# A change to a kernel

A Trainium2 kernel in Tile. Each change is traced through the code before it is run; then its result is given, and at the end why.

## The inputs

From the reference program:

~~~python
kernel_name = 'mk_conv_seq_d2_conv_nhwc96_6575f0'
~~~

The reference program's inputs, by name, type and shape:

~~~text
x: float32 [4, 128, 96, 96]
L0_conv_g_w: float32 [64, 128]
L0_conv_g_b: float32 [64]
L0_conv_theta_w: float32 [64, 128]
L0_conv_theta_b: float32 [64]
L0_conv_phi_w: float32 [64, 128]
L0_conv_phi_b: float32 [64]
L0_conv_W_w: float32 [128, 64]
L0_conv_W_b: float32 [128]
L0_conv_bn_gamma: float32 [128]
L0_conv_bn_beta: float32 [128]
L0_conv_bn_mean: float32 [128]
L0_conv_bn_var: float32 [128]
L1_conv_g_w: float32 [64, 128]
L1_conv_g_b: float32 [64]
L1_conv_theta_w: float32 [64, 128]
L1_conv_theta_b: float32 [64]
L1_conv_phi_w: float32 [64, 128]
L1_conv_phi_b: float32 [64]
L1_conv_W_w: float32 [128, 64]
L1_conv_W_b: float32 [128]
L1_conv_bn_gamma: float32 [128]
L1_conv_bn_beta: float32 [128]
L1_conv_bn_mean: float32 [128]
L1_conv_bn_var: float32 [128]
~~~

## The kernel

This version passes the check below. Parts that the changes do not touch are left out, as marked.

~~~python
from contextlib import ExitStack
import concourse.bass as bass
import concourse.tile as tile
from concourse import mybir
from concourse.bass import ts
from concourse.masks import make_identity
from concourse._compat import with_exitstack
F32 = mybir.dt.float32
I32 = mybir.dt.int32
AF = mybir.ActivationFunctionType
ALU = mybir.AluOpType
AX = mybir.AxisListType
PSUM = bass.MemoryType.PSUM
P = 128
B, C, CI, H, W = 4, 128, 64, 96, 96
HW = H * W
NK = (H // 2) * (W // 2)
QT = 512
NQ = HW // QT
KT = 128
NKT = NK // KT
GT = 6
CC = 4 * W
MC = 384
NMC = NK // MC
BN_EPS = 1e-5
PARAMS = ["g_w", "g_b", "theta_w", "theta_b", "phi_w", "phi_b", "W_w", "W_b",
          "bn_gamma", "bn_beta", "bn_mean", "bn_var"]
PT = 2 * QT
NP = HW // PT
KB = 2
NB = NKT // KB
FIRST = 7
NU = 4
UB = 3
UN = 4 * W
UK = UN // 4
TB = NKT // 2
STEPS = (8, 9, 11, 12, 14, 17, 20, 23)
THETAS = 6
ALONE = (1, 10)
LOADS = (4, 12)
STORE = 3
DRAIN = 15
FOLDS = (8, 9, 11, 12, 15), (17, 18, 20, 21, 24)
HALVES = (11, 1)
SOON = 8
NORM, PROJECT = (1, 11), (3, 13)
PREPARE = (1, 4, 10)
SQ = 32
EXPS = 5
WARM = (5, 3)
CYCLE = 2 * NB
ORDER = ((0, 0), (1, 0), (0, 1), (2, 0), (1, 1), (3, 0), (2, 1), (3, 1))
SHIFT = 35.0
SUM_MIN, SUM_MAX = 1e-20, 1e30
@with_exitstack
def shifted_blocks(ctx: ExitStack, tc: tile.TileContext, x: bass.AP, layers, out: bass.AP, flag):
    nc = tc.nc
    const = ctx.enter_context(tc.tile_pool(name="const", bufs=1))
    prep = ctx.enter_context(tc.tile_pool(name="prep", bufs=1))
    xp = ctx.enter_context(tc.tile_pool(name="xp", bufs=3))
    kvp = ctx.enter_context(tc.tile_pool(name="kvp", bufs=2))
    work = ctx.enter_context(tc.tile_pool(name="work", bufs=2))
    rowp = ctx.enter_context(
        tc.tile_pool(name="rowp", bufs=2, space=bass.MemoryType.DRAM)
    )
    ps_sc = ctx.enter_context(tc.tile_pool(name="ps_sc", bufs=2, space=PSUM))
    ps_av = ctx.enter_context(tc.tile_pool(name="ps_av", bufs=1, space=PSUM))
    ps_misc = ctx.enter_context(tc.tile_pool(name="ps_misc", bufs=2, space=PSUM))
# ... lines 71 to 73 left out
    ident = const.tile([P, P], F32, name="ident")
    make_identity(nc, ident)
    eps = const.tile([P, 1], F32, name="eps")
    nc.vector.memset(eps, BN_EPS)
    nshift = const.tile([P, 1], F32, name="nshift")
    nc.vector.memset(nshift, -SHIFT)
    ones = const.tile([P, CI], F32, name="ones")
    nc.vector.memset(ones, 1.0)
    notes = const.tile([P, len(ORDER) * NP + 1, 2], F32, name="notes")
    nc.vector.memset(notes, 0.0)
    stage = const.tile([P, NK], F32, name="stage")
    pooled = const.tile([P, 2, UB * UK], F32, name="pooled")
    sums = [const.tile([P, 2, UN], F32, name=f"sums_{i}") for i in range(2)]
    parts = const.tile([P, SQ], F32, name="parts")
    nc.vector.memset(parts, 1.0)
    limits = const.tile([P, 2], F32, name="limits")
    for i, limit in enumerate((SUM_MAX, 1.0 / SUM_MIN)):
        nc.vector.memset(limits[:, i : i + 1], limit)
    def new_x(b):
        return xp.tile([C, HW], F32, tag="x", name=f"x_{b}")
    def load_part(b, xt, i, n):
        src = x[b].rearrange("c h w -> c (h w)")
        nc.sync.dma_start(out=xt[:, ts(i, HW // n)], in_=src[:, ts(i, HW // n)])
    def load_x(b, n=6):
        xt = new_x(b)
        for i in range(n):
            load_part(b, xt, i, n)
        return xt
    def as_row(src):
        return src.rearrange("(o c) -> o c", o=1)
    def transposed(src, rows, cols, name, ps=None):
        if ps is None:
            ps = ps_misc.tile([P, QT], F32, tag="misc", name=f"{name}_ps")
        nc.tensor.transpose(ps[:cols, :rows], src, ident[:rows, :rows])
        t = const.tile([cols, rows], F32, name=name)
        nc.vector.tensor_copy(t, ps[:cols, :rows])
        return t
    def turned(dst, src):
        squares = [(i, j) for i in range(src.shape[0] // SQ) for j in range(src.shape[1] // SQ)]
        def step(some):
            for i, j in some:
                nc.vector.transpose(dst[ts(j, SQ), ts(i, SQ)], src[ts(i, SQ), ts(j, SQ)])
        return [lambda n=n: step(squares[n : n + 4]) for n in range(0, len(squares), 4)]
    class Layer:
        def __init__(self, l, p):
            self.l, self.p, self.col = l, p, {}
        def load_gphi(self, engines):
            self.gphi_nat = prep.tile([2 * CI, C], F32, tag="gphi_nat", name=f"gphi_nat_{self.l}")
            for i, key in enumerate(("g", "phi")):
                engines[i].dma_start(out=self.gphi_nat[ts(i, CI), :], in_=self.p[f"{key}_w"])
        def load_theta(self, engine):
            self.theta_nat = prep.tile([CI, C], F32, tag="theta_nat", name=f"theta_nat_{self.l}")
            engine.dma_start(out=self.theta_nat, in_=self.p["theta_w"])
        def load_W(self, engine):
            self.W_nat = prep.tile([C, CI], F32, tag="W_nat", name=f"W_nat_{self.l}")
            engine.dma_start(out=self.W_nat, in_=self.p["W_w"])
            self.g_b = prep.tile([C, CI], F32, tag="g_b", name=f"g_b_{self.l}")
            engine.dma_start(out=self.g_b, in_=self.p["g_b"].partition_broadcast(C))
        def make_std(self):
            self.std = prep.tile([C, 1], F32, name=f"std_{self.l}")
            nc.scalar.activation(self.std, self.col["bn_var"], AF.Sqrt, bias=eps)
        def make_gphi(self):
            self.gphi = transposed(self.gphi_nat, 2 * CI, C, f"gphiT_{self.l}")
        def make_theta(self, ps=None):
            self.theta = transposed(self.theta_nat, CI, C, f"thetaT_{self.l}", ps=ps)
        def make_scale(self):
            nc.vector.reciprocal(self.inv, self.std)
            nc.vector.tensor_mul(self.inv, self.inv, self.col["bn_gamma"])
            nc.vector.tensor_scalar(self.W_bn, self.W_nat, self.inv, None, ALU.mult)
        def steps_gphi(self):
            self.gphi = const.tile([C, 2 * CI], F32, name=f"gphiT_{self.l}")
            return turned(self.gphi, self.gphi_nat)
        def steps_mixed(self):
            low, high = slice(0, CI), slice(CI, P)
            g, phi = slice(0, CI), slice(CI, 2 * CI)
            m = self.mixed = const.tile([P, 7, CI], F32, name=f"mixed_{self.l}")
            w, theta = self.gphi, self.theta
            sub, add = nc.vector.tensor_sub, nc.vector.tensor_add
            def crossed():
                nc.scalar.copy(m[low, 3, :], theta[high])
                nc.scalar.copy(m[high, 1:3, :], w[low].rearrange("p (i c) -> p i c", i=2))
                nc.scalar.copy(m[high, 5, :], theta[low])
            def lower():
                sub(m[low, 1, :], w[low, g], w[low, phi])
                sub(m[low, 2, :], w[low, g], m[low, 3, :])
                sub(m[low, 4, :], w[low, g], theta[low])
                sub(m[low, 6, :], m[low, 1, :], theta[low])
                add(m[low, 5, :], m[low, 6, :], m[low, 3, :])
                sub(m[high, 0, :], w[high, g], m[high, 1, :])
            def upper():
                for i in (1, 2):
                    sub(m[high, i, :], m[high, i, :], w[high, phi])
                sub(m[high, 3, :], w[high, g], w[high, phi])
                sub(m[high, 4, :], w[high, g], theta[high])
                sub(m[high, 5, :], m[high, 5, :], theta[high])
            def crossed_again():
                nc.scalar.copy(m[high, 6, :], m[low, 6, :])
                nc.scalar.copy(m[low, 0, :], m[high, 0, :])
            def last():
                add(m[high, 6, :], m[high, 6, :], w[high, phi])
            return [crossed, lower, upper, crossed_again, last]
        def steps_theta(self):
            self.theta = const.tile([C, CI], F32, name=f"thetaT_{self.l}")
            return turned(self.theta, self.theta_nat)
        def steps_W(self):
            self.W = const.tile([2 * CI, C], F32, name=f"WT_{self.l}")
            self.W_bn = prep.tile([C, CI], F32, tag="W_bn", name=f"W_bn_{self.l}")
            self.inv = prep.tile([C, 1], F32, name=f"inv_{self.l}")
            twice = lambda: nc.scalar.copy(self.W[CI:, :], self.W[:CI, :])
            return [self.make_scale] + turned(self.W[:CI, :], self.W_bn) + [twice, self.make_shift]
        def make_shift(self):
            nc.vector.tensor_mul(self.g_b, self.g_b, self.W_bn)
            through = prep.tile([C, 1], F32, name=f"through_{self.l}")
            nc.vector.tensor_reduce(through, self.g_b, AX.X, ALU.add)
            shift = const.tile([C, 1], F32, name=f"shift_{self.l}")
            nc.vector.tensor_sub(shift, self.col["W_b"], self.col["bn_mean"])
            nc.vector.scalar_tensor_tensor(
                shift, shift, self.inv, self.col["bn_beta"], op0=ALU.mult, op1=ALU.add
            )
            nc.vector.tensor_add(shift, shift, through)
            self.shift = shift
    def columns(wanted, name, engine):
        rows = prep.tile([SQ, C], F32, name=f"rows_{name}")
        nc.vector.memset(rows, 0.0)
        for i, (w, key) in enumerate(wanted):
            n = w.p[key].shape[0]
            for h in range(C // n):
                engine.dma_start(out=rows[i : i + 1, ts(h, n)], in_=as_row(w.p[key]))
        def make(ps=None):
            if ps is None:
                cols = const.tile([C, SQ], F32, name=f"cols_{name}")
                for step in turned(cols, rows):
                    step()
            else:
                cols = transposed(rows[: len(wanted), :], len(wanted), C, f"cols_{name}", ps=ps)
            for i, (w, key) in enumerate(wanted):
                w.col[key] = cols[:, i : i + 1]
        return make
    def two_banks(name):
        return [ps_misc.tile([P, QT], F32, tag="misc", name=f"{name}_{i}") for i in range(2)]
    def crosswise(part, take):
        def half(step):
            for c in range(2):
                for i in range(2):
                    out, lhsT, rhs = part(i, ts(i ^ step, CI), c)
                    nc.tensor.matmul(out, lhsT=lhsT, rhs=rhs, start=step == 0, stop=step == 1)
        return (lambda: half(0)), (lambda: half(1)), take
    class Block:
        def __init__(self, xt, w, store, name):
            self.xt, self.w, self.store, self.name = xt, w, store, name
            self.whole, self.gphi = False, stage
        def begin_keys(self):
            name = self.name
            self.phi = kvp.tile([P, NK], F32, tag="phi", name=f"phi_{name}")
            self.gT = kvp.tile([P, NKT, CI], F32, tag="gT", name=f"gT_{name}")
            self.centre = kvp.tile([P, 1], F32, tag="centre", name=f"centre_{name}")
            if not self.whole:
                self.thetas = rowp.tile([P, HW // 2], F32, tag="thetas", name=f"thetas_{name}")
        def keys_of(self, k, c, h):
            if self.whole:
                return self.phi[ts(h, CI), ts(2 * k + c, CI)]
            plane = h if k < TB else 1 - h
            return self.planes()[ts(h, CI), plane, ts(2 * (k % TB) + c, CI)]
        def planes(self):
            return self.phi.rearrange("p (i n) -> p i n", i=2)
        def chunk(self, k, rows):
            first, height, left, width = ((0, 8, 0, 64), (8, 8, 0, 64), (0, 16, 64, 32))[k % 3]
            first += k // 3 * 16
            pixels = self.xt[rows, :].rearrange("p (h w) -> p h w", w=W)
            return pixels[:, first : first + height, left : left + width]
        def pool(self, k, ps):
            w = self.chunk(k, slice(0, CI)).shape[2] // 2
            nc.vector.tensor_reduce(
                self.gphi[:, ts(k, KT)].rearrange("p (h w) -> p h w", w=w),
                ps.rearrange("p (h a w b) -> p h w a b", a=2, b=2, w=w),
                AX.XY,
                ALU.max,
            )
        def products(self, k, ps, upper=True, lower=True):
            pixels = self.chunk(k, slice(0, P))
            n = pixels.shape[1] // 2
            some = slice(0 if upper else n, 2 * n if lower else n)
            cols = slice(0 if upper else QT // 2, QT if lower else QT // 2)
            for c in range(2):
                nc.tensor.matmul(
                    ps[ts(c, CI), cols], lhsT=self.w.gphi[:, ts(c, CI)],
                    rhs=pixels[:, some, :], start=True, stop=True,
                )
        def banks(self, j):
            if j % 2 == 0:
                return two_banks(f"gphi_ps_{self.name}_{j}")
            ps = ps_sc.tile([P, PT], F32, tag="sc", name=f"gphi_ps_{self.name}_{j}")
            return [ps[:, ts(i, QT)] for i in range(2)]
        def pooled(self, j):
            pss = self.banks(j)
            for step in (self.products, self.pool):
                for i in range(2):
                    step(j * KB + i, pss[i])
        def pooled_first(self, between):
            pss = self.banks(0) + self.banks(1)
            self.products(0, pss[0])
            self.products(2, pss[2], lower=False)
            between()
            self.pool(0, pss[0])
            self.products(1, pss[1])
            self.pool(1, pss[1])
            self.products(2, pss[2], upper=False)
            self.products(3, pss[3])
            return pss[2:]
        def chunks(self, j):
            pss = two_banks(f"gphi_ps_{self.name}_{j}")
            def part(i, rows, c):
                return (
                    pss[i][ts(c, CI), :], self.w.gphi[rows, ts(c, CI)],
                    self.chunk(j * KB + i, rows),
                )
            def take():
                for i in range(2):
                    self.pool(j * KB + i, pss[i])
            return crosswise(part, take)
        def centring(self, n):
            centre, gphi = self.centre, self.gphi
            nc.vector.tensor_reduce(centre[CI:, :], gphi[CI:, : n * KT], AX.X, ALU.add)
            nc.vector.tensor_scalar(
                centre[CI:, :], centre[CI:, :], -1.0 / (n * KT), None, ALU.mult
            )
        def centred(self, keys):
            nc.scalar.activation(
                self.phi[CI:, keys], self.gphi[CI:, keys], AF.Identity, bias=self.centre[CI:, :]
            )
        def copied(self, keys):
            nc.scalar.copy(self.phi[:CI, keys], self.phi[CI:, keys])
        def batch(self, j):
            self.centred(ts(j, KB * KT))
            self.copied(ts(j, KB * KT))
        def square(self, i, k):
            tiles = ts(i, GT)
            g = self.gphi[:CI, :].rearrange("p (t k) -> p t k", k=KT)
            for c in range(CI // 32):
                nc.vector.transpose(
                    self.gT[ts(k, 32), tiles, ts(c, 32)], g[ts(c, 32), tiles, ts(k, 32)]
                )
    class Unit:
        def __init__(self, blk, u):
            self.blk, self.u, self.name = blk, u, f"{blk.name}_{u}"
            self.s = stage.rearrange("p (i n) -> p i n", n=UN)
            self.half = sums[1][:CI, :, : UN // 2]
            self.steps = (
                (self.split, self.split_sum), (self.second, self.second_sum),
                (self.third, self.third_sum), (self.fourth, self.fourth_sum),
                (self.fifth, self.fifth_sum), (self.sixth, self.sixth_sum),
                (self.seventh, self.seventh_sum), (self.eighth, self.eighth_sum),
            )
        def columns(self, j):
            return ts(UB * self.u + j, UN)
        def pixels(self, j, rows):
            halves = self.blk.xt[rows, :].rearrange("p (c n) -> p c n", c=2)
            return halves[:, :, self.columns(j)]
        def build(self):
            low, high = slice(0, CI), slice(CI, P)
            one, two = sums
            def load(dst, src):
                return lambda: nc.sync.dma_start(out=dst(), in_=src())
            def add(dst, src):
                return lambda: nc.gpsimd.dma_start(out=dst(), in_=src(), accum_op=ALU.add)
            def x(j, rows):
                return lambda: self.pixels(j, rows)
            def of(tile, rows):
                return lambda: tile[rows]
            return [
                (2, load(of(two, high), x(0, low))),
                (3, load(lambda: self.half, lambda: self.pixels(0, high)[:, :, UN // 2 :])),
                (4, add(of(two, high), x(1, low))),
                (5, load(of(one, low), x(0, low))),
                (5, load(of(one, high), x(1, low))),
                (6, add(of(one, low), x(0, high))),
                (8, add(of(one, high), of(one, low))),
                (10, load(of(two, high), x(0, low))),
                (11, add(of(one, low), x(2, low))),
                (11, add(of(one, high), x(1, high))),
                (14, add(of(one, low), x(2, high))),
                (14, add(of(one, high), x(2, high))),
                (16, add(of(two, high), x(2, low))),
                (17, add(of(one, low), x(1, high))),
                (20, add(of(one, low), x(1, low))),
            ]
        def both(self, *some):
            self.pss = two_banks(f"unit_ps_{self.name}")
            self.A, self.B = (ps[:, :UN] for ps in self.pss)
            for c in range(2):
                for bank, (lhsT, rhs) in zip(self.pss, some):
                    nc.tensor.matmul(
                        bank[ts(c, CI), :UN], lhsT=lhsT, rhs=rhs[:, c, :], start=True, stop=True
                    )
        def mixed(self, rows, i):
            return self.blk.w.mixed[rows, i, :]
        def part(self, lhsT, rhs, i):
            for c in range(2):
                nc.tensor.matmul(
                    self.pss[i][ts(c, CI), ts(i, UN // 2)], lhsT=lhsT, rhs=rhs[:, c, :],
                    start=True, stop=True,
                )
        def split(self):
            self.pss = two_banks(f"unit_ps_{self.name}")
            high = slice(CI, P)
            self.part(self.mixed(high, 0), self.pixels(0, high)[:, :, : UN // 2], 0)
        def split_rest(self):
            self.part(self.mixed(slice(0, CI), 0), self.half, 1)
        def split_sum(self):
            for i in range(2):
                cols = ts(i, UN // 2)
                nc.scalar.copy(self.s[:, 5, cols], self.pss[i][:, cols])
        def second(self):
            low, high = slice(0, CI), slice(CI, P)
            self.both(
                (self.mixed(low, 1), self.pixels(1, low)), (self.mixed(high, 2), sums[1][high])
            )
            nc.scalar.copy(self.s[:, 4, :], self.A)
        def second_sum(self):
            nc.vector.tensor_add(self.s[:, 3, :], self.s[:, 4, :], self.B)
        def third(self):
            low, high = slice(0, CI), slice(CI, P)
            self.both(
                (self.blk.w.gphi[low, :CI], sums[0][low]), (self.mixed(high, 1), sums[0][high])
            )
            nc.scalar.copy(self.s[:, 1, :], self.A)
        def third_sum(self):
            nc.vector.tensor_add(self.s[:, 5, :], self.s[:, 5, :], self.A)
            nc.vector.tensor_sub(self.s[:, 2, :], self.s[:, 1, :], self.B)
            nc.vector.tensor_add(self.s[:, 3, :], self.s[:, 3, :], self.s[:, 2, :])
        def fourth(self):
            low, high = slice(0, CI), slice(CI, P)
            self.both(
                (self.mixed(low, 4), self.pixels(2, low)),
                (self.mixed(high, 4), self.pixels(2, high)),
            )
            nc.scalar.copy(self.s[:, 0, :], self.A)
        def fourth_sum(self):
            nc.vector.tensor_add(self.s[:, 1, :], self.s[:, 1, :], self.A)
            nc.vector.tensor_add(self.s[:, 5, :], self.s[:, 0, :], self.B)
        def fifth(self):
            low, high = slice(0, CI), slice(CI, P)
            self.both(
                (self.mixed(low, 2), sums[0][low]), (self.blk.w.gphi[high, CI:], sums[0][high])
            )
        def fifth_sum(self):
            nc.vector.tensor_sub(self.s[:, 1, :], self.s[:, 1, :], self.A)
            nc.vector.tensor_sub(self.s[:, 2, :], self.B, self.s[:, 2, :])
            nc.vector.tensor_sub(self.s[:, 0, :], self.s[:, 0, :], self.B)
            nc.vector.tensor_sub(self.s[:, 3, :], self.s[:, 2, :], self.s[:, 4, :])
        def sixth(self):
            low, high = slice(0, CI), slice(CI, P)
            self.both(
                (self.mixed(low, 3), sums[0][low]), (self.mixed(high, 3), self.pixels(1, high))
            )
        def sixth_sum(self):
            bias = self.blk.w.col["theta_b"]
            nc.vector.tensor_add(self.s[:, 2, :], self.s[:, 2, :], self.B)
            nc.vector.scalar_tensor_tensor(
                self.s[:, 3, :], self.A, bias, self.s[:, 1, :], op0=ALU.add, op1=ALU.subtract
            )
            nc.vector.tensor_sub(self.s[:, 4, :], self.s[:, 4, :], self.A)
            nc.vector.scalar_tensor_tensor(
                self.s[:, 5, :], self.s[:, 3, :], bias, self.s[:, 5, :],
                op0=ALU.subtract, op1=ALU.add,
            )
            self.put_theta(2, 3)
        def seventh(self):
            low, high = slice(0, CI), slice(CI, P)
            self.both((self.mixed(low, 5), sums[0][low]), (self.mixed(high, 5), sums[1][high]))
        def seventh_sum(self):
            bias = self.blk.w.col["theta_b"]
            for i, ps in ((1, self.B), (4, self.A)):
                nc.vector.scalar_tensor_tensor(
                    self.s[:, i, :], ps, bias, self.s[:, i, :], op0=ALU.add, op1=ALU.add
                )
            self.put_theta(0, 1)
        def eighth(self):
            low, high = slice(0, CI), slice(CI, P)
            self.both((self.mixed(low, 6), sums[0][low]), (self.mixed(high, 6), sums[0][high]))
        def eighth_sum(self):
            nc.vector.tensor_sub(self.s[:, 4, :], self.s[:, 4, :], self.A)
            nc.vector.tensor_sub(self.s[:, 0, :], self.s[:, 0, :], self.A)
            nc.vector.tensor_add(self.s[:, 0, :], self.s[:, 0, :], self.B)
            self.put_theta(1, 4)
        def put_theta(self, j, i):
            nc.sync.dma_start(out=self.blk.thetas[:, self.columns(j)], in_=self.s[:, i, :])
        def pool(self, side, j, i):
            nc.vector.tensor_reduce(
                pooled[:, side, ts(j, UK)].rearrange("p (h w) -> p h w", w=W // 2),
                self.s[:, i, :].rearrange("p (h a w b) -> p h w a b", a=2, b=2, w=W // 2),
                AX.XY,
                ALU.max,
            )
        def pools(self):
            return [
                (11, lambda: self.pool(0, 0, 5)), (13, lambda: self.pool(1, 0, 3)),
                (16, lambda: self.pool(1, 1, 3)), (18, lambda: self.pool(0, 1, 2)),
                (19, lambda: self.pool(0, 2, 5)), (23, lambda: self.pool(1, 2, 0)),
                (21, lambda: self.square(0)), (22, lambda: self.square(1)),
            ] + ([(23, self.centring), (26, self.spread)] if self.u == 0 else [(24, self.spread)])
        def centring(self):
            centre = self.blk.centre
            nc.vector.tensor_reduce(centre[:CI, :], pooled[:CI, 1, :], AX.X, ALU.add)
            nc.vector.tensor_scalar(
                centre[:CI, :], centre[:CI, :], -1.0 / (UB * UK), None, ALU.mult
            )
        def spread(self):
            src = pooled[:, 1, :].rearrange("p (b k) -> p b k", k=32)
            planes = self.blk.planes().rearrange("p i (t k) -> p i t k", k=KT)
            if self.u == 0:
                nc.scalar.copy(self.blk.centre[CI:, :], self.blk.centre[:CI, :])
            dst = planes[:, :, :, ts(self.u, 32)]
            nc.scalar.activation(dst[:, 0], src, AF.Identity, bias=self.blk.centre)
            for h in range(2):
                nc.scalar.copy(dst[ts(1 - h, CI), 1], dst[ts(h, CI), 0])
        def square(self, side):
            src = pooled[ts(side, CI), 0, :].rearrange("p (b k) -> p b k", k=32)
            for c in range(CI // 32):
                nc.vector.transpose(
                    self.blk.gT[ts(self.u, 32), ts(side, TB), ts(c, 32)], src[ts(c, 32)]
                )
    class Pair:
        def __init__(self, blk, p, number):
            self.blk, self.p, self.number = blk, p, number
            self.name = f"{blk.name}_{p}"
            self.es = {}
            self.last = number == len(ORDER) * NP - 1
        def runs(self, full):
            if self.blk.whole:
                return full[:, ts(self.p, PT)].rearrange("p (r n) -> p r n", r=2)
            return full.rearrange("p (r n) -> p r n", r=2)[:, :, ts(self.p, QT)]
        def theta(self, ps):
            for h in range(2):
                nc.tensor.matmul(
                    ps[ts(h, CI), :], lhsT=self.blk.w.theta,
                    rhs=self.runs(self.blk.xt)[:, h, :], start=True, stop=True,
                )
        def load_theta(self):
            self.th = work.tile([P, QT], F32, tag="theta", name=f"theta_{self.name}", bufs=3)
            nc.sync.dma_start(out=self.th, in_=self.blk.thetas[:, ts(self.p, QT)])
        def theta_alone(self):
            pss = two_banks(f"theta_ps_{self.name}")
            def make():
                for c in range(2):
                    for r in range(2):
                        nc.tensor.matmul(
                            pss[r][ts(c, CI), :], lhsT=self.blk.w.theta[ts(r, CI), :],
                            rhs=self.runs(self.blk.xt)[ts(r, CI), c, :],
                            start=True, stop=True,
                        )
            def take():
                self.take_theta(pss[0])
                nc.vector.tensor_add(self.th, self.th, pss[1])
            return make, take
        def take_theta(self, ps):
            self.th = work.tile([P, QT], F32, tag="theta", name=f"theta_{self.name}", bufs=3)
            nc.scalar.activation(self.th, ps, AF.Identity, bias=self.blk.w.col["theta_b"])
        def scores(self, k, rowwise=False):
            ps = ps_sc.tile([P, PT], F32, tag="sc", name=f"sc_{self.name}_{k}")
            for i in range(4):
                h, c = divmod(i, 2) if rowwise else (i % 2, i // 2)
                nc.tensor.matmul(
                    ps[ts(c, CI), ts(h, QT)], lhsT=self.blk.keys_of(k, c, h),
                    rhs=self.th[ts(h, CI), :], start=True, stop=True,
                )
            e = work.tile([P, PT], F32, tag="exp", name=f"exp_{self.name}_{k}", bufs=EXPS)
            nc.scalar.activation(e, ps, AF.Exp, bias=nshift)
            self.es[k] = e
        def add_up(self, k):
            e = self.es[k]
            if k == 1:
                self.sum = work.tile([P, PT], F32, tag="sum", name=f"sum_{self.name}")
                nc.vector.tensor_add(self.sum, self.es[0], e)
            elif k > 1 and not (self.last and k == NKT - 1):
                nc.vector.tensor_add(self.sum, self.sum, e)
        def values(self, k):
            if k == 0:
                self.av = ps_av.tile([P, PT], F32, tag="av", name=f"av_{self.name}")
            e = self.es[k]
            for h in range(2):
                for r in range(2):
                    nc.tensor.matmul(
                        self.av[ts(h, CI), ts(r, QT)], lhsT=self.blk.gT[ts(r, CI), k, :],
                        rhs=e[ts(r, CI), ts(h, QT)],
                        start=(k == 0), stop=(k == NKT - 1),
                    )
            if k == NKT - 1 and not self.last:
                self.halves = work.tile([P, PT], F32, tag="halves", name=f"halves_{self.name}")
                nc.scalar.copy(self.halves, self.av)
        def last_denominators(self):
            n = QT // 2
            self.rc = self.sum[:, :QT]
            own, other = self.rc[:, :n], self.rc[:, n:]
            den = ps_sc.tile([P, PT], F32, tag="sc", name="den_last_ps")[:, :n]
# ... lines 569 to 589 left out
        def folds(self):
# ... lines 591 to 593 left out
            def cross():
                self.turned = work.tile(
                    [P, QT], F32, tag="turned", name=f"turned_{self.name}", bufs=1
                )
                nc.sync.dma_start(out=self.turned[low], in_=self.sum[high, :QT])
                nc.sync.dma_start(out=self.turned[high], in_=self.sum[low, QT:])
            def add():
                for h in range(2):
                    nc.gpsimd.dma_start(
                        out=self.turned[ts(h, CI)], in_=self.sum[ts(h, CI), ts(h, QT)],
                        accum_op=ALU.add,
                    )
            def cross_again():
                for i, j, k in quads:
                    nc.sync.dma_start(
                        out=folded()[ts(i, SQ)], in_=self.turned[ts(j, SQ), ts(k, n)]
                    )
            def add_again():
                for i, j, k in quads:
                    nc.gpsimd.dma_start(
                        out=folded()[ts(i, SQ)], in_=self.turned[ts(i, SQ), ts(k, n)],
                        accum_op=ALU.add,
                    )
            def turn():
# ... lines 618 to 622 left out
                both = work.tile([P, 2, SQ], F32, tag="both", name=f"both_{self.name}", bufs=1)
# ... lines 624 to 627 left out
                row = rowp.tile([2, QT], F32, tag="row", name=f"row_{self.name}")
# ... lines 629 to 641 left out
        def turn(self, h):
            if h == 0:
                self.turned = work.tile(
                    [P, QT], F32, tag="turned", name=f"turned_{self.name}", bufs=1
                )
            nc.vector.transpose(self.turned, self.sum[:, ts(h, QT)])
            nc.vector.tensor_reduce(
                parts[:, ts(h, QT // SQ)],
                self.turned.rearrange("p (b k) -> p b k", k=SQ), AX.X, ALU.add,
            )
        def invert(self):
            four = work.tile(
                [SQ, P // SQ, SQ], F32, tag="four", name=f"four_{self.name}", bufs=1
            )
            both = work.tile([P, 2, SQ], F32, tag="both", name=f"both_{self.name}", bufs=1)[:SQ]
# ... lines 657 to 673 left out
        def add_halves(self):
            self.y = self.halves[:, :QT]
            if self.number < late:
                nc.gpsimd.dma_start(out=self.y, in_=self.halves[:, QT:], accum_op=ALU.add)
            else:
                nc.vector.tensor_add(self.y, self.y, self.halves[:, QT:])
        def normalise(self):
            nc.vector.tensor_mul(self.y, self.y, self.rc)
        def multiply(self):
            self.pss = two_banks(f"W_ps_{self.name}")
            for c in range(2):
                for h in range(2):
                    nc.tensor.matmul(
                        self.pss[h][ts(c, CI), :], lhsT=self.blk.w.W[ts(h, CI), ts(c, CI)],
                        rhs=self.y[ts(h, CI), :], start=True, stop=True,
                    )
        def add(self):
            here = self.runs(self.blk.xt)
            if self.number < late:
# ... lines 693 to 700 left out
                )
            else:
                for h in range(2):
                    dst = here[:, h, :]
# ... lines 705 to 708 left out
        def put(self):
            if self.blk.store is not None:
                nc.sync.dma_start(out=self.runs(self.blk.store), in_=self.runs(self.blk.xt))
        def finish(self, check, result):
            n = QT // 2
            good = check()
            y = work.tile([P, PT], F32, tag="halves", name=f"halves_{self.name}")
            for i in range(2):
                rows = [slice(r, r + 1) for r in range(2)] if i == 0 else [slice(0, 2)]
                for r in rows:
                    here = [t.rearrange("p (r n) -> p r n", r=2)[:, r, ts(i, n)] for t in (y, self.av)]
                    rc = self.rc[:, ts(i, n)].unsqueeze(1).to_broadcast([P, r.stop - r.start, n])
                    nc.vector.tensor_mul(*here, rc)
            last = ps_sc.tile([P, PT], F32, tag="sc", name=f"W_ps_{self.name}")
            both = last.rearrange("p (r n) -> p r n", r=2)[:, :, :n]
            pss = [two_banks(f"W_ps_{self.name}"), [last[:, ts(h, QT)] for h in range(2)]]
            for i in range(2):
                for r in range(2):
# ... lines 727 to 735 left out
            def part(full, i):
                return self.runs(full)[:, :, ts(i, n)]
            for i in range(2):
                here = part(self.blk.xt, i)
                sums = [(here, both)]
                if i == 0:
                    sums = [(here[:, h, :], pss[0][h][:, :n]) for h in range(2)]
                for dst, ps in sums:
                    nc.vector.scalar_tensor_tensor(
                        dst, ps, self.blk.w.shift, dst, op0=ALU.add, op1=ALU.add
                    )
                nc.sync.dma_start(out=part(self.blk.store, i), in_=here)
    def thetas(both):
        pss = two_banks(f"theta_ps_{both[0].name}")
        def part(i, rows, c):
            pair = both[i]
            return (
                pss[i][ts(c, CI), :], pair.blk.w.theta[rows, :],
                pair.runs(pair.blk.xt[rows, :])[:, c, :],
            )
        def take():
            for i in range(2):
                both[i].take_theta(pss[i])
        return crosswise(part, take)
    ws = [Layer(l, p) for l, p in enumerate(layers)]
    ws[0].load_gphi((nc.scalar, nc.sync))
    xs = {0: load_x(0, 12)}
    ws[0].load_theta(nc.scalar)
    first_cols = columns(
        [(ws[0], "theta_b"), (ws[0], "bn_var"), (ws[1], "bn_var")], "first", nc.scalar
    )
    nc.scalar.preload_act_table(AF.Sqrt)
    rest = ("bn_gamma", "bn_beta", "bn_mean", "W_b")
    other_cols = columns(
        [(w, key) for w in ws for key in rest] + [(ws[1], "theta_b")], "other", nc.sync
    )
    ws[0].load_W(nc.sync)
    blocks = []
    for b, l in ORDER:
        store = out[b].rearrange("c h w -> c (h w)") if l else None
        blocks.append(Block(None, ws[l], store, f"{b}_{l}"))
    def set_x(n):
        blocks[n].xt = xs[ORDER[n][0]]
    def begin(n):
        blocks[n].begin_keys()
    pairs = [Pair(blk, p, n * NP + p) for n, blk in enumerate(blocks) for p in range(NP)]
    total = len(pairs) * NB
    warm = ps_av.tile([P, PT], F32, tag="av", name="warm_ps")
    def busy(n):
        for i in range(n):
            nc.tensor.matmul(warm[:, :P], lhsT=ident, rhs=ident, start=True, stop=True)
    set_x(0)
    blocks[0].whole = True
    begin(0)
    b0 = blocks[0]
    busy(WARM[0])
    ws[0].make_gphi()
    busy(WARM[1])
    second_batch = b0.pooled_first(lambda: ws[0].make_theta(warm[:, QT:]))
    b0.centring(KB)
    b0.batch(0)
    for j in range(1, FIRST):
        if j == 1:
            for i in range(KB):
                b0.pool(KB + i, second_batch[i])
            first_cols(warm[:, :QT])
        else:
            b0.pooled(j)
        if j == 3:
            th = ps_sc.tile([P, PT], F32, tag="sc", name="theta_ps_0")[:, :QT]
            pairs[0].theta(th)
            pairs[0].take_theta(th)
        if j < FIRST - 1:
            b0.batch(j)
        if j == 1:
            for w in ws:
                w.make_std()
            nc.scalar.preload_act_table(AF.Exp)
    for k in range(KT // 32):
        b0.square(0, k)
    xs[1] = load_x(1)
    after = {8: [other_cols]}
    for i, step in enumerate(ws[0].steps_mixed()):
        after[3 + i] = after.get(3 + i, []) + [step]
    for i, step in enumerate(ws[0].steps_W()):
        after[(10, 11, 12, 13, 17)[i]] = [step]
    after[9] = [lambda: ws[1].load_gphi((nc.sync, nc.sync)), lambda: ws[1].load_theta(nc.sync)]
    after[17] += [lambda: ws[1].load_W(nc.sync)]
    steps = [lambda i=i: late_steps("gphi", i) for i in range(4)]
    steps += [lambda i=i: late_steps("theta", i) for i in range(2)]
    steps += [lambda i=i: late_steps("mixed", i) for i in range(5)]
    steps += [lambda i=i: late_steps("W", i) for i in range(5)]
    made = {}
    def late_steps(what, i):
        if i == 0:
            made[what] = getattr(ws[1], f"steps_{what}")()
        made[what][i]()
    for i, step in enumerate(steps):
        after[CYCLE + i // len(PREPARE) * CYCLE + PREPARE[i % len(PREPARE)]] = [step]
    keys = {2 * j: (0, FIRST + j) for j in range(NB - FIRST)}
    squares = {k: [(1, k)] for k in range(4)} | {5: [(2, k) for k in range(4)]}
    stages, tails = {}, {}
    def later(t, step):
        tails.setdefault(t, []).append(step)
    for n in range(1, len(blocks)):
        first = (n - 1) * NP * NB // CYCLE * CYCLE
        later(first, lambda n=n: set_x(n))
        later(first + STEPS[3], lambda n=n: begin(n))
        for u in range(NU):
            unit, cycle = Unit(blocks[n], u), first + u * CYCLE
            for i, t in enumerate(STEPS):
                assert cycle + t not in stages
                stages[cycle + t] = (unit, i)
            for i, step in unit.build() + unit.pools():
                later(cycle + i, step)
    loads = {
        2 * CYCLE + 7 + i // 2 * CYCLE + i % 2 * 7: (2, i) for i in range(6)
    } | {
        14 * CYCLE + 14 + (i + 1) // 2 * CYCLE - i % 2 * 7: (3, i) for i in range(6)
    }
    late = len(pairs) - 2
    ends = {
        total - 3: (NKT - 8,), total - 2: (NKT - 7,), total - 1: (NKT - 6, NKT - 5),
        total: range(NKT - 4, NKT),
    }
    gone, pending = [], (None, None)
    for t in range(total + 1):
        q, s = 2 * (t // CYCLE), t % CYCLE
        even, odd = pairs[q : q + 2] if t < total else (None, None)
        first, second, take = None, *pending
        pending = (None, None)
        unit, stage_of = stages.get(t, (None, None))
        assert unit is None or (t not in keys and second is None)
        if t in keys:
            n, i = keys[t]
            first, *pending = blocks[n].chunks(i)
        elif unit:
            first, take = unit.steps[stage_of]
            second = unit.split_rest if stage_of == 0 else None
        elif t == THETAS:
            first, *pending = thetas(pairs[1:3])
        elif 0 < q < NP - 1 and s in ALONE:
            second, take = pairs[q + 1 + ALONE.index(s)].theta_alone()
        elif t == total - 1:
            second, take = even.multiply, even.add
        elif gone and s in PROJECT:
            pair = gone[PROJECT.index(s)]
            second, take = pair.multiply, pair.add
            later(t + STORE, pair.put)
        if t < total:
            now, j = divmod(t, NB)
            if s == 0 and q:
                gone = pairs[q - 2 : q]
            if s == 0 and q < late:
                for pair, at in zip((even, odd), FOLDS):
                    for i, step in zip(at, pair.folds()):
                        later(t + i, step)
            for i, at in enumerate(LOADS):
                if s == at and NP - 1 <= q < len(pairs) - 1 - i:
                    pairs[q + 1 + i].load_theta()
            if q == late and s == DRAIN:
                nc.gpsimd.drain()
            if t in loads:
                b, i = loads[t]
                if i == 0:
                    xs[b] = new_x(b)
                load_part(b, xs[b], i, 6)
        for i in range(KB):
            if t < total:
                pairs[now].scores(j * KB + i, rowwise=stage_of == 0 and i == 1)
            if i == 0 and first:
                first()
        if second:
            second()
        for i in range(KB):
            if t < total:
                pairs[now].add_up(j * KB + i)
            if i == (stage_of == 0) and take:
                take()
        if t == 0:
            b0.batch(FIRST - 1)
        if t - 1 in keys and t < NB:
            b0.batch(keys[t - 1][1])
        if t:
            before, j = divmod(t - 1, NB)
            for k in ends.get(t, range(j * KB, (j + 1) * KB)):
                pairs[before].values(k)
        if t < total:
            for i, pair in enumerate(gone):
                if s == NORM[i]:
                    pair.normalise()
            for i, pair in enumerate((even, gone[1] if gone else None)):
                if pair is None:
                    continue
                sooner = q == late and i == 0
                if sooner and s in (SOON, SOON + 1):
                    pair.turn(s - SOON)
                if s == (SOON + 2 if sooner else HALVES[i]):
                    pair.add_halves()
                if sooner and s == SOON + 2:
                    pair.invert()
            if q == late and s == 15:
                even.normalise()
        if t == total - 1:
            odd.last_denominators()
        for i, k in squares.get(t, []):
            b0.square(i, k)
        for step in tails.pop(t, []):
            step()
        for step in after.pop(t, []):
            step()
    assert not after and not tails
    good = const.tile([P, 2], F32, name="good")
    def check():
        ps = ps_sc.tile([P, PT], F32, tag="sc", name="good_ps")[:1, :1]
        nc.vector.tensor_reduce(good, notes.rearrange("p n w -> p w n"), AX.X, ALU.add)
        nc.vector.tensor_tensor(good, good, limits, op=ALU.is_le)
        for i in range(2):
            nc.tensor.matmul(
                ps, lhsT=ones[:, :1], rhs=good[:, i : i + 1], start=i == 0, stop=i == 1
            )
        return ps
    def result(ps):
        nc.vector.tensor_scalar(flag, ps, 2 * P - 0.5, None, ALU.is_lt)
    pairs[-1].finish(check, result)
@with_exitstack
def general_blocks(ctx: ExitStack, tc: tile.TileContext, x: bass.AP, layers, out: bass.AP):
    nc = tc.nc
    const = ctx.enter_context(tc.tile_pool(name="const", bufs=1))
    prep = ctx.enter_context(tc.tile_pool(name="prep", bufs=2))
    xp = ctx.enter_context(tc.tile_pool(name="xp", bufs=2))
    yp = ctx.enter_context(tc.tile_pool(name="yp", bufs=1))
    kvp = ctx.enter_context(tc.tile_pool(name="kvp", bufs=2))
    work = ctx.enter_context(tc.tile_pool(name="work", bufs=3))
    ps_max = ctx.enter_context(tc.tile_pool(name="ps_max", bufs=3, space=PSUM))
    ps_sc = ctx.enter_context(tc.tile_pool(name="ps_sc", bufs=2, space=PSUM))
    ps_av = ctx.enter_context(tc.tile_pool(name="ps_av", bufs=2, space=PSUM))
    ps_misc = ctx.enter_context(tc.tile_pool(name="ps_misc", bufs=1, space=PSUM))
    ident = const.tile([P, P], F32, name="ident")
    make_identity(nc, ident)
    eps = const.tile([P, 1], F32, name="eps")
    nc.vector.memset(eps, BN_EPS)
    def load_x(b):
        xt = xp.tile([C, HW], F32, tag="x", name=f"x_{b}")
        src = x[b].rearrange("c h w -> c (h w)")
        n = 6
        for i in range(n):
            nc.gpsimd.dma_start(out=xt[:, ts(i, HW // n)], in_=src[:, ts(i, HW // n)])
        return xt
    def as_column(src):
        return src.rearrange("(c o) -> c o", o=1)
    def column(src, name):
        t = const.tile([src.shape[0], 1], F32, name=name)
        nc.gpsimd.dma_start(out=t, in_=as_column(src))
        return t
    def transposed(src, rows, cols, name):
        ps = ps_misc.tile([P, QT], F32, tag="misc", name=f"{name}_ps")
        nc.tensor.transpose(ps[:cols, :rows], src, ident[:rows, :rows])
        t = const.tile([cols, rows], F32, name=name)
        nc.vector.tensor_copy(t, ps[:cols, :rows])
        return t
    def load_layer(l, p):
        w = {}
        for name, pair in (("theta", ("theta", "theta")), ("gphi", ("g", "phi"))):
            nat = prep.tile([2 * CI, C], F32, tag="wnat", name=f"{name}_nat_{l}")
            bias = const.tile([2 * CI, 1], F32, name=f"{name}_b_{l}")
# ... lines 1002 to 1011 left out
        std = const.tile([C, 1], F32, name=f"std_{l}")
        nc.scalar.activation(std, var, AF.Sqrt, bias=eps)
        inv = const.tile([C, 1], F32, name=f"inv_{l}")
        nc.vector.reciprocal(inv, std)
        nc.vector.tensor_mul(inv, inv, gamma)
        shift = const.tile([C, 1], F32, name=f"shift_{l}")
# ... lines 1018 to 1020 left out
        W_nat = prep.tile([C, CI], F32, tag="Wnat", name=f"W_nat_{l}")
        nc.gpsimd.dma_start(out=W_nat, in_=p["W_w"])
        W_bn = prep.tile([C, CI], F32, tag="Wbn", name=f"W_bn_{l}")
        nc.vector.tensor_scalar(W_bn, W_nat, inv, None, ALU.mult)
        w["W"] = transposed(W_bn, C, CI, f"WT_{l}")
        return w
    def keys_and_values(xt, w, name):
        gphi = kvp.tile([P, NK], F32, tag="gphi", name=f"gphi_{name}")
        phi1 = kvp.tile([CI + 1, NK], F32, tag="phi1", name=f"phi1_{name}")
        gT = kvp.tile([P, NKT, 2 * CI], F32, tag="gT", name=f"gT_{name}")
        nc.gpsimd.memset(phi1[CI:, :], 1.0)
        nc.gpsimd.memset(gT[:, :, CI:], 1.0)
        def pooled(r):
            ps = ps_sc.tile([P, QT], F32, tag="sc", name=f"gphi_ps_{name}_{r}")
            nc.tensor.matmul(
                ps[:, :CC], lhsT=w["gphi"], rhs=xt[:, ts(r, CC)], start=True, stop=True
            )
            full = work.tile([P, CC], F32, tag="full", name=f"full_{name}_{r}")
            nc.scalar.activation(full, ps[:, :CC], AF.Identity, bias=w["gphi_b"])
            half = work.tile([P, CC // 2], F32, tag="half", name=f"half_{name}_{r}")
            fv = full.rearrange("p (n d) -> p n d", d=2)
            nc.vector.tensor_max(half, fv[:, :, 0], fv[:, :, 1])
            hv = half.rearrange("p (h d w) -> p h d w", d=2, w=W // 2)
            nc.vector.tensor_max(
                gphi[:, ts(r, CC // 4)].rearrange("p (h w) -> p h w", w=W // 2),
                hv[:, :, 0],
                hv[:, :, 1],
            )
        def spread(i):
            keys = ts(i, GT * KT)
            nc.scalar.copy(phi1[:CI, keys], gphi[CI:, keys])
            ps = ps_max.tile([P, QT], F32, tag="mx", name=f"gT_ps_{name}_{i}")
            for j in range(GT):
                nc.tensor.transpose(
                    ps[:, ts(j, CI)], gphi[:CI, ts(i * GT + j, KT)], ident[:CI, :CI]
                )
            nc.vector.tensor_copy(
                gT[:, ts(i, GT), :CI],
                ps[:, : GT * CI].rearrange("p (t c) -> p t c", c=CI),
            )
        per = GT * KT * 4 // CC
# ... lines 1062 to 1067 left out
    def stage1(xt, w, phis, name):
        th = work.tile([P, QT], F32, tag="theta", name=f"theta_{name}")
        mx = work.tile([P, QT // P, NMC], F32, tag="mxs", name=f"mx_{name}")
        nm = work.tile([P, QT // P], F32, tag="nm", name=f"nm_{name}")
        def theta():
            ps = ps_misc.tile([P, QT], F32, tag="misc", name=f"theta_ps_{name}")
            nc.tensor.matmul(ps, lhsT=w["theta"], rhs=xt, start=True, stop=True)
            nc.scalar.activation(th, ps, AF.Identity, bias=w["theta_b"])
        def pair(a, c):
            pss = []
            for h in range(2):
                ps = ps_max.tile([P, QT], F32, tag="mx", name=f"max_ps_{name}_{a}_{c + h}")
# ... lines 1080 to 1091 left out
        def negmax():
            nc.vector.tensor_reduce(nm, mx, AX.X, ALU.max, negate=True)
        def row():
            ps = ps_misc.tile([P, QT], F32, tag="misc", name=f"m_ps_{name}")
            for a in range(QT // P):
                nc.tensor.transpose(ps[:1, ts(a, P)], nm[:, a : a + 1], ident)
            nc.scalar.copy(th[CI : CI + 1, :], ps[:1, :])
# ... lines 1099 to 1107 left out
    def finish(av, xt, w, dst, store, name):
        rc = work.tile([CI, QT], F32, tag="rc", name=f"rc_{name}")
        y = work.tile([CI, QT], F32, tag="y", name=f"y_{name}")
        def recip(i):
            nc.vector.reciprocal(rc[:, ts(i, P)], av[CI:, ts(i, P)])
        def norm():
            nc.vector.tensor_mul(y, av[:CI, :], rc)
        def project():
            ps = ps_misc.tile([P, QT], F32, tag="misc", name=f"W_ps_{name}")
            nc.tensor.matmul(ps, lhsT=w["W"], rhs=y, start=True, stop=True)
            nc.vector.scalar_tensor_tensor(
                dst, ps, w["shift"], xt, op0=ALU.add, op1=ALU.add
            )
            if store is not None:
                nc.gpsimd.dma_start(out=store, in_=dst)
        steps = {i: (lambda i=i: recip(i)) for i in range(QT // P)}
# ... lines 1124 to 1126 left out
    def run(steps):
        for s in sorted(steps):
            steps[s]()
    def stage2(th, phi1, gT, hooks, name):
        av = ps_av.tile([P, QT], F32, tag="av", name=f"av_{name}")
        es = {}
        def scores(k):
            ps = ps_sc.tile([P, QT], F32, tag="sc", name=f"sc_{name}_{k}")
            nc.tensor.matmul(
                ps, lhsT=phi1[:, ts(k, KT)], rhs=th[: CI + 1, :], start=True, stop=True
            )
            e = work.tile([P, QT], F32, tag="exp", name=f"exp_{name}_{k}", bufs=4)
            nc.scalar.activation(e, ps, AF.Exp)
            es[k] = e
        scores(0)
        for k in range(NKT):
# ... lines 1143 to 1147 left out
            nc.tensor.matmul(
                av, lhsT=gT[:, k, :], rhs=es.pop(k), start=(k == 0), stop=(k == NKT - 1)
            )
        return av
    def block(xt, w, yt, store, name):
        gphi, phi1, gT = keys_and_values(xt, w, name)
        phis = (phi1, gphi)
        th, first = stage1(xt[:, ts(0, QT)], w, phis, f"{name}_0")
        run(first)
        ending = {}
        for i in range(NQ):
            tag = f"{name}_{i}"
            hooks = [ending]
            nxt = None
            if i + 1 < NQ:
                nxt, steps = stage1(xt[:, ts(i + 1, QT)], w, phis, f"{name}_{i + 1}")
                hooks.append(steps)
            av = stage2(th, phi1, gT, hooks, tag)
            if yt is not None:
                dst, to = yt[:, ts(i, QT)], None
            else:
                dst = work.tile([C, QT], F32, tag="out", name=f"out_{tag}")
                to = store[:, ts(i, QT)]
            ending = finish(av, xt[:, ts(i, QT)], w, dst, to, tag)
            th = nxt
        run(ending)
    xt = load_x(0)
    ws = [load_layer(l, p) for l, p in enumerate(layers)]
    for b in range(B):
        nxt = load_x(b + 1) if b + 1 < B else None
        yt = yp.tile([C, HW], F32, tag="y1", name=f"y1_{b}")
        block(xt, ws[0], yt, None, f"{b}_0")
        block(yt, ws[1], None, out[b].rearrange("c h w -> c (h w)"), f"{b}_1")
        xt = nxt
def nonlocal_blocks(tc: tile.TileContext, x: bass.AP, layers, out: bass.AP):
    with tc.tile_pool(name="flag", bufs=1) as pool:
        flag = pool.tile([1, 1], I32, name="flag")
        shifted_blocks(tc, x, layers, out, flag)
        bad = tc.nc.values_load(flag[0:1, 0:1])
        with tc.If(bad > 0):
            general_blocks(tc, x, layers, out)
_INS = ["x"] + [f"L{l}_conv_{p}" for l in range(2) for p in PARAMS]
_OUTS = [((B, C, H, W), "float32")]
def kernel(**inputs):
# ... lines 1192 to 1198 left out
    for name in _INS:
        a = _np.ascontiguousarray(inputs[name])
        arrays[f"in_{name}_dram"] = a
        args[name] = nc.dram_tensor(f"in_{name}_dram", a.shape, _mybir.dt.from_np(a.dtype), kind="ExternalInput").ap()
    outs = []
    for i, (shape, dtype) in enumerate(_OUTS):
        dt = _mybir.dt.from_np(_np.dtype(dtype))
        outs.append(nc.dram_tensor(f"out_{i}_dram", shape, dt, kind="ExternalOutput").ap())
# ... lines 1207 to 1213 left out
~~~

## The check

Each version is built for the chip and then run in the instruction-level simulator with its race detector on. The run must end, and the outputs must be finite and agree with the reference within bounds. A version can fail by a data race, a semaphore race, a deadlock, NaN or inf, wrong values, a read of memory that it has not written, or a refusal by the build. The simulator fills memory that was never written with NaN and refuses most reads of bytes that still belong to an earlier tile. Tile gives a tile its slot at its first write; tiles of one tag take their slots in the order in which the code first writes them, while other ready work may be reordered; a deadlock over slots is found when the kernel is built.

## Change 1, to the kernel above

~~~diff
--- before.py
+++ after.py
@@ -864,11 +864,14 @@
         even, odd = pairs[q : q + 2] if t < total else (None, None)
         first, second, take = None, *pending
         pending = (None, None)
+        if t == 1:
+            first, second = second, None
         unit, stage_of = stages.get(t, (None, None))
         assert unit is None or (t not in keys and second is None)
         if t in keys:
             n, i = keys[t]
-            first, *pending = blocks[n].chunks(i)
+            half, *pending = blocks[n].chunks(i)
+            first, second = (None, half) if t == 0 else (half, None)
         elif unit:
             first, take = unit.steps[stage_of]
             second = unit.split_rest if stage_of == 0 else None
~~~

### Trace

1. The diff, in order.
- Hunk a: at `t == 1`, `first, second = second, None` moves the pending callable into `first` and clears `second`. It touches no buffer itself; `take` is kept.
- Hunk b: in `if t in keys`, the first callable of `chunks(i)` is named `half`; at t = 0 it goes to `second`, at any other key trip `first, second = (half, None)`. Touched: the two "misc" PSUM tiles from `two_banks`, `stage` through `pool`, `phi` through `batch`.

2. Constants. NK = 48·48 = 2304, NKT = 18, KB = 2, NB = 9, FIRST = 7, CYCLE = 18. `keys = {2 * j: (0, FIRST + j) for j in range(NB - FIRST)}` gives {0: (0, 7), 2: (0, 8)}. `chunks` returns `crosswise(part, take)` = (half(0), half(1), take). half(0) has `start=step == 0` true; half(1) has start false, stop true.

3. Old order. t=0: `first` = half(0) of chunk 7, pending = (half(1), take). t=1: second = half(1), take = pool of tiles 14, 15. t=2: `first` = half(0) of chunk 8. t=3: half(1), pool of tiles 16, 17.

4. New order, t=0. Pending is (None, None). `first, second = (None, half)`. Sequence: scores(0), scores(1), then `second()` = half(0) of chunk 7; take is None. `b0.batch(6)` follows. half(0) writes `pss[i][ts(c, CI), :]` for i, c in 0..1, all with start, rows `ts(i ^ 0, CI)`.

5. t=1. `first, second, take = None, half(1), take`; the new lines give first = half(1), second = None. Is `first` overwritten by a later branch? `stages` starts at cycle 0 + STEPS = 8, so unit is None; 1 not in keys; THETAS = 6; `0 < q` is false with q = 0; `gone` is empty since `s == 0 and q` has not held. No branch fires. Sequence: scores(2), `first()` = half(1), scores(3), no second; add_up(2), then `i == (stage_of == 0)`: stage_of is None, so the comparison is i == False, true at i = 0, and take pools tiles 14, 15. half(1) is traced before the pool, and half(0) before half(1). `t - 1 in keys` gives `b0.batch(7)`, keys 1792..2047, after the pool wrote them.

6. The assert `unit is None or ...` at t = 0..3: unit is None, so it holds.

7. t=2. Pending was reset to (None, None) at t=1 and no branch refilled it, so the incoming second is already None. Does `(half, None)` drop a pending half? Only if the trip right before a key trip left one pending; keys are 0 and 2, so nothing is lost. first = half(0) of chunk 8, pending = (half(1), take). t=3: second = half(1), take pools 16, 17, `batch(8)`. Identical to step 3. From t=4 through the last trip, t = total = 72·9 = 648, neither new condition is met.

8. Accumulation bits. The Trainium skill, "PSUM — Partial Sum Buffer", states that a first matmul clears the bits of its bank on the quadrants it writes, and a second group starting in that bank and quadrant would spoil the first. half(0): c=0 writes quadrants 0-1, c=1 quadrants 2-3, per bank i; four groups, disjoint bank × quadrant. Between half(0) (end of t=0) and half(1) (t=1) TensorE runs scores(2) only, into an "sc" tile, a different live tile. `values` of t=0 is skipped by `if t:`, and values at t=1 come after half(1) into "av". No start lands in the two misc banks in between.

9. Row tiles into one bank. Bank i receives row half i in half(0) and row half i^1 in half(1); two writes from different row tiles into one bank at once would collide. What separates them? New TensorE order: half(0) ends with (c=1, i=1, rows 64:128) into bank 1; then the four matmuls of scores(2); then half(1) begins with (c=0, i=0, rows 64:128) into bank 0. The skill's TensorE page states that matmuls start and end in program order. Formerly three score groups lay between the halves, now one group of four K=64, N=512 matmuls alternating row halves h = 0,1,0,1. The first half(1) matmul, rows 64:128, must follow scores(2)'s matmuls on rows 64:128 and columns 0:64 (h=1, c=0), which were issued after all of half(0). The second, rows 0:64 into bank 1, follows scores(2) on the same tile (h=0, c=0). These intervening matmuls occupy the same array tiles, so the halves are still separated, provided the scheduler keeps scores(2) between them; that remains a residual risk.

10. Slots. ps_misc has bufs=2, tag "misc". At t=0 the two tiles are first written slightly later; prior holders (`pooled(6)`, even j) are released by their pools, traced before the loop. The next misc tiles come at t=2, after take at t=1. "sc" order is scores 0,1,2,3 as before; scores(2) needs exp(0) done, which depends on no misc tile. No cycle.

11. Data order. scores(14..17) occur at t=7, 8, after batch(7) at t=1 and batch(8) at t=3. `squares[5]` reads `stage` tiles 12..17 at t=5, all pooled by t=3. No new operand, shape or space.

12. Weighing. The change only moves both halves of chunk 7 relative to the score matmuls; every group still starts, accumulates and is pooled in order. The riskiest access is half(1) into the misc banks from the opposite row tile, kept apart from half(0) by `pairs[now].scores(j * KB + i, ...)` for key tile 2, traced ahead of `first()`. The forecast is a pass, with a PSUM conflict as the remote alternative.

Verdict before the run: it passes the check (chance of passing: 85 in 100).

### Result

The version failed with a data race.

~~~text
PsumBankConflict: PSUM bank conflict (core 0): PE WRITE(gphi_ps_0_0_7_0_270) and the earlier PE WRITE(gphi_ps_0_0_7_0_270) both use PSUM bank 7, partitions 0-31, and nothing orders them: the earlier instruction is PE instruction #52 and engine PE is only synchronized with PE instructions through #47. PSUM collision: two Tensor Engine matmuls from different row tiles (stationary operands at SBUF partitions 0 and 64, tiling mode 64x64) write the same PSUM bank quadrant (partitions 0-63 and 0-63) without ordering. The PE array runs different row tiles of one tiling mode concurrently; on trn2 this is NRT error 1004 (PSUM_COLLISION) at 4 or more fp32 columns per matmul and silently wrong sums at 1-2 columns.
Prior Instruction I-286 :  PE Matmult wait:S[DVE_49]>=27 out=[dt.float32@gphi_ps_0_0_7_0_270_set:[[512, 64], [1, 512]]] in=[dt.float32@x_0_112_set+6208:[[9216, 64], [96, 16], [1, 32]], dt.float32@gphiT_0_161_set:[[128, 64], [1, 64]]] start_tensor_calc=True stop_tensor_calc=False tile_size=(64, 64) tile_position=(0, 0) 
Current Instruction I-303 :  PE Matmult out=[dt.float32@gphi_ps_0_0_7_0_270_set:[[512, 64], [1, 512]]] in=[dt.float32@x_0_112_set+596032:[[9216, 64], [96, 16], [1, 32]], dt.float32@gphiT_0_161_set+8192:[[128, 64], [1, 64]]] start_tensor_calc=False stop_tensor_calc=True tile_size=(64, 64) tile_position=(64, 0) 
~~~

## Trying a fix

The message says that the first matmul of half(1) of chunk 7, row tile 64, writes bank 7 while PE #52, row tile 0 and the same bank, is unordered; PE has synchronised with itself only through #47. Counted from the code, scores(0) is #44-47, scores(1) #48-51 and half(0) #52-55. scores(2) reuses the "sc" slot of scores(0), so it waits for exp 0, which proves #47 and no more. The t == 0 line puts half(0) behind both score groups, and the t == 1 line puts half(1) right after scores(2). Queue order, on which step 9 leans, does not separate row tiles. A repair needs half(0) covered by exp 0's wait. Moving half(1) back behind scores(3) would prove only #51, so half(0) has to precede scores(0).

~~~diff
--- before.py
+++ after.py
@@ -872,5 +872,7 @@
             n, i = keys[t]
             half, *pending = blocks[n].chunks(i)
-            first, second = (None, half) if t == 0 else (half, None)
+            if t == 0:
+                half()
+            first, second = (None if t == 0 else half), None
         elif unit:
             first, take = unit.steps[stage_of]
~~~

half(0) becomes #44-47 and scores(0) #48-51. The wait of scores(2) for exp 0 then covers all of half(0) before half(1), whose earlier place at t = 1 stays. Chunk 8 keeps its old order. half(0) still waits for the pools of the preceding misc tiles, which need nothing from the scores, so no cycle arises. The risk is that the scheduler places scores(0) ahead of half(0); the printed numbers match trace order exactly, so this weighs little. Chance of passing: 88 in 100.

The patched version passed the check.

The run confirms that with half(0) ahead of scores(0) the race report is gone and the version passes; the patched version was not run on a chip. This is a cure by a real wait, with half(1) kept early. It gives up the change's later place for half(0), which now runs even before its original place. "A repair needs half(0) covered by exp 0's wait" and "half(0) has to precede scores(0)" are too strong: the starting kernel passes with half(0) after scores(0) and half(1) after scores(3).

## Why change 1 failed

Different row tiles may not use one PSUM bank at the same time, and software must synchronize them. The rule comes from the message and from the Trainium skill, "PSUM — Partial Sum Buffer". Before the change, half(0) stood ahead of scores(1) and half(1) behind scores(3). scores(3) needs the slot of scores(1), freed by an `AF.Exp` that waits for matmuls issued after half(0).

On a chip an overlap gives error 1004 at 512 columns; in the failing version no semaphore excludes it, though whether the timing produces it was not run.

The trace in hindsight. Step 9 asked the right question and closed it wrongly: "These intervening matmuls occupy the same array tiles, so the halves are still separated". It took instructions standing between the halves, plus program order of matmuls, as ordering. The PSUM page leaves different row tiles to software synchronization. Step 12 repeated the argument and called the conflict "remote".

The step never asked which wait separated the halves in the passing order. Step 10 held the needed fact, "scores(2) needs exp(0) done", and used it only for deadlock. The patched version makes that same wait cover half(0), by issuing half(0) before scores(0). Step 3's listing, extended with the score groups, would have shown which wait covers which half.

The counts hold: three groups before, one after, total = 648.

To carry over. When a change moves matmuls that write one PSUM bank and quadrant from different row tiles of one tiling mode, find the semaphore wait or explicit drain on TensorE, between them or (a wait) on the second itself, that implies the first has completed, such as a slot reuse whose releasing reader waits on a later matmul. Matmuls merely issued in between do not order them.
